# A change to a kernel

A Trainium2 kernel in raw Bass. Each change is traced through the code before it is run; then its result is given, and at the end why.

## The inputs

From the reference program:

~~~python
kernel_name = 'mk_lm_tower_d1_tok_ids1024_r4_bd65de'
~~~

The reference program's inputs, by name, type and shape:

~~~text
x: int32 [32, 128]
L0_tok_emb0: float32 [5000, 256]
L0_tok_emb1: float32 [10000, 64]
L0_tok_emb2: float32 [10000, 16]
L0_tok_emb3: float32 [7000, 4]
L0_tok_proj0: float32 [256, 256]
L0_tok_proj1: float32 [256, 64]
L0_tok_proj2: float32 [256, 16]
L0_tok_proj3: float32 [256, 4]
L0_attn_w1_w: float32 [256, 256]
L0_attn_w1_b: float32 [256]
L0_attn_v1_w: float32 [256, 256]
L0_attn_v1_b: float32 [256]
L0_attn_w2_w: float32 [256, 256]
L0_attn_w2_b: float32 [256]
L0_attn_conv_w: float32 [256, 1, 3]
L0_attn_A: float32 [256, 16]
L0_attn_B_ssm: float32 [256, 16]
L0_attn_C_ssm: float32 [256, 16]
L0_attn_D_ssm: float32 [256]
L0_ffn_t_emb: float32 [4, 256]
L0_ffn_sw1: float32 [256, 512]
L0_ffn_sb1: float32 [512]
L0_ffn_sw3: float32 [256, 512]
L0_ffn_sb3: float32 [512]
L0_ffn_sw2: float32 [512, 256]
L0_ffn_sb2: float32 [256]
L0_ffn_w1: float32 [8, 256, 256]
L0_ffn_b1: float32 [8, 256]
L0_ffn_w2: float32 [8, 256, 256]
L0_ffn_b2: float32 [8, 256]
~~~

## The kernel

This version passes the check below. Parts that the changes do not touch are left out, as marked.

~~~python
from contextlib import ExitStack
import concourse.bass as bass
from concourse import mybir
F32 = mybir.dt.float32
F32R = mybir.dt.float32r
F16 = mybir.dt.float16
I32 = mybir.dt.int32
ALU = mybir.AluOpType
ACT = mybir.ActivationFunctionType
AX_X = mybir.AxisListType.X
P = 128
BATCH, SEQ, D = 32, 128, 256
VOCAB = 32000
CAT = 384
KC = CAT // P
HALVES = D // P
RES = 8
GROUPS = BATCH * SEQ // (P * RES)
GTOK = P * RES
BLK = 512
STATES = 16
HS = 512
HR = 256
UNITS = 8
EMB_SCALE = float(D) ** 0.5
EPS = 1e-5
CH = 16
NQ = D // CH
TRIGHT, TLEFT = 4, 6
TRING = TRIGHT + TLEFT
YLEN = 256
PAIRS = CH // 2
HALF = SEQ // 2
C_W1B, C_V1B, C_CONV = 0, 2, 4
C_A, C_B, C_C, C_D = 10, 42, 74, 106
C_SB1, C_SB3, C_B1 = 108, 112, 116
NSMALL = 132
OLD, SHARED, NEW = range(3)
PLAN = [(OLD, 0, 0), (OLD, 1, 1), (SHARED, 0, 2), (SHARED, 1, 0), (SHARED, 2, 2), (SHARED, 3, 0), (NEW, 0, 2), (NEW, 1, 3)]
LEAD = 5
X1, V = range(2)
PROJ = [(X1, 0), (X1, 1), (V, 0), (X1, 2), (V, 1), (X1, 3), (V, 2), (V, 3)]
X1_AT = [PROJ.index((X1, g)) for g in range(4)]
def slot_of(r):
    return 3 * r % RES
def tower(nc, ids, table, small, rows, w_a, w_b, w_e, kernel_rows, h_rows, out):
    ctx = ExitStack()
    with ctx:
        _tower(nc, ctx, ids, table, small, rows, w_a, w_b, w_e, kernel_rows, h_rows, out)
def _tower(nc, ctx, ids, table, small, rows, w_a, w_b, w_e, kernel_rows, h_rows, out):
    def sem(name):
        return ctx.enter_context(nc.semaphore(name))
    def sb(stack, name, shape, dt, side):
        return stack.enter_context(nc.sbuf_tensor(name, shape, dt, side=side))
    R, L = "right", "left"
# ... lines 56 to 63 left out
    stat = sb(ctx, "stat", [P, 4, 6], F32, R)
    mv = sb(ctx, "mv", [P, 4, 2], F32, R)
    rstd = sb(ctx, "rstd", [P, 4], F32, R)
    shift = sb(ctx, "shift", [P, 4], F32, R)
    minus_half = sb(ctx, "minus_half", [P, 1], F32, R)
    zero = sb(ctx, "zero", [P, 1], F32, R)
# ... lines 70 to 78 left out
    raw_a = flat[:, raw_at:raw_at + (KC + 4) * D]
# ... lines 80 to 82 left out
    cat = sb(mem_a, "cat", [P, RES, CAT], F32, L)
# ... lines 84 to 89 left out
    hn = sb(mem_a, "hn", [P, 4, D], F32, L)
    h_ring = sb(mem_a, "h_ring", [P, 4, D], F32, L)
# ... lines 92 to 96 left out
    wv_hi = sb(mem_a, "wv_hi", [P, 2, HALVES, D], F32R, L)
    wv_lo = sb(mem_a, "wv_lo", [P, 2, HALVES, D], F32R, L)
# ... lines 99 to 123 left out
    h2nT_hi = sb(ctx, "h2nT_hi", [P, 2, HALVES, BLK], F32R, R)
    h2nT_lo = sb(ctx, "h2nT_lo", [P, 2, HALVES, BLK], F32R, R)
    hid_hi = sb(ctx, "hid_hi", [P, 4, BLK], F32R, R)
    hid_lo = sb(ctx, "hid_lo", [P, 4, BLK], F32R, R)
    act_out = sb(ctx, "act_out", [P, 4, BLK], F32, R)
    o_sb = sb(ctx, "o_sb", [P, 2, GROUPS, D], F32, R)
    ex_hi, ex_lo = [ex0_hi, ex1_hi], [ex0_lo, ex1_lo]
    ps = [ctx.enter_context(nc.psum_tensor(f"ps{i}", [P, BLK], F32)) for i in range(8)]
    CATP, EMBP, HNP, XP, MM = ps[0:2], ps[2:4], ps[4], ps[5], ps[6:8]
    ids_in = sem("ids_in")
    vec_in = sem("vec_in")
    wa_in = sem("wa_in")
    rows_in = sem("rows_in")
    first_row_in = sem("first_row_in")
    ident_step = sem("ident_step")
    half_set = sem("half_set")
    pad_zero = sem("pad_zero")
    row_zero = sem("row_zero")
    wa_hi = sem("wa_hi")
    wa_lo = sem("wa_lo")
    wv_lo_done = sem("wv_lo_done")
    abar_done = sem("abar_done")
    k_step = sem("k_step")
    k_pool = sem("k_pool")
    k_out = sem("k_out")
# ... lines 149 to 151 left out
    mask_step = sem("mask_step")
    gathered = [sem(f"gathered{r}") for r in range(RES)]
    cat_tr = sem("cat_tr")
    catT_hi_done = sem("catT_hi_done")
# ... lines 156 to 161 left out
    eps_done = sem("eps_done")
    rstd_done = sem("rstd_done")
    shift_done = sem("shift_done")
    hn_first = sem("hn_first")
    hn_done = sem("hn_done")
    hn_turned = sem("hn_turned")
    hnT_hi_done = sem("hnT_hi_done")
# ... lines 169 to 172 left out
    conv_left = sem("conv_left")
# ... lines 174 to 214 left out
    def f32(ap):
        return ap.bitcast(F32)
    def need(eng, signal, count, passed=None, value=1):
        if isinstance(count, int):
            if count > 0:
                eng.wait_ge(signal, count)
            return
        if passed is not None:
            eng.compute_val(count)
            eng.wait_ge(passed, value)
        eng.wait_ge(signal, count)
    def phase_a(i):
        def there(back):
            return 0 <= i - back < GROUPS if isinstance(i, int) else True
        out_ = []
        def add(name, back, index):
            if there(back):
                out_.append((name, i - back if back else i, index))
        def behind(name, r, lag, positions=range(RES)):
            at = (r - 3 - lag) % RES
            if at in positions:
                add(name, 1 if r >= 3 + lag else 2, positions.index(at))
        for r in range(RES):
            add("cat", 0, r)
            behind("out", r, 1)
            back, pair = (0, r - 3) if r >= 3 else (1, RES - 2)
            first_group = isinstance(i, int) and i == back
            def add_norm():
                if r % 2:
                    add("norm", back, pair)
                    add("norm", back, pair + 1)
            if not first_group:
                add_norm()
            add("emb", 0, r - 1) if r else add("emb", 1, RES - 1)
            add("stats", 0, r - 1) if r else add("stats", 1, RES - 1)
            add("aggr", 0, r - 1) if r else add("aggr", 1, RES - 1)
            if first_group:
                add_norm()
            behind("conv_left", r, 1, X1_AT)
            if r % 2 == 0:
                add("eps", 0, r - 2) if r else add("eps", 1, RES - 2)
            behind("conv_right", r, 1, X1_AT)
            if r in (0, 2):
                add("hn", 1, 2 + r // 2)
            if r in (4, 6):
                add("hn", 0, (r - 4) // 2)
            behind("x", r, 3, X1_AT)
            behind("silu", r, 2, X1_AT)
            add("mm", 2, 5 + r) if r < 3 else add("mm", 1, r - 3)
        return out_
    def need_hn(eng, i, r):
        if isinstance(i, int) and i <= 0:
            if i == 0:
                eng.wait_ge(hn_first, r + 1)
        else:
            need(eng, hn_done, RES * (i - 1) + r + 1)
    def run_phase_a(eng, tasks):
        def body(i):
            for name, group, index in phase_a(i):
                if name in tasks:
                    tasks[name](group, index)
        body(0)
        body(1)
        with eng.Fori(2, GROUPS) as i:
            body(i)
        body(GROUPS)
        body(GROUPS + 1)
    K_FIRST = 1 + 2 * 5 + 1
    BIAS_STEPS = 1 + 2 * RES
    def hn_bank():
        return HNP[:, :].rearrange("c (r h p) -> c h p r", r=2, h=HALVES)
    def hnT_at(t, i, pair):
        v = t[:, bass.ds(i & 1, 1), :, :].rearrange("c o h (p r) -> c (o h) p r", r=RES)
        return v[:, :, :, 2 * pair:2 * pair + 2]
    def x_bank():
        return XP[:, :].rearrange("u (b c) -> u c b", b=4)
    def x_at(t, i, u):
        k, half = u // 2, u % 2
        return t[:, half * P:(half + 1) * P, bass.ds(8 * i + 4 * k, 4)]
    def toep(q):
        slot = q % TRING
        return toep_r[:, slot, :, :, :, :] if slot < TRIGHT else toep_l[:, slot - TRIGHT, :, :, :, :]
    def y_part(q, bank, w):
        v = ps[2 * (q % 2) + bank][:, :].rearrange("t (c w b) -> t b w c", w=2, b=BATCH)
        return v[:, :, w, :]
    def y_at(q, bank):
        first = q * CH + bank * CH // 2
        return y_sb[:, :, first:first + CH // 2]
    def yt_bank(u):
        return ps[4 * (1 - u // 8) + u % 4]
    def tr2_bank(e, g):
        bank = ps[5 if isinstance(e, int) and e == 0 and g % 2 else 7]
        return bank[:, 0:D].rearrange("c (h p) -> c h p", h=HALVES)
    def w2_bank(e, g):
        return ps[(4, 5, 6, 3)[g] if isinstance(e, int) and e == 0 else 6]
    def z_cols(e, g):
        r = (3 * e) & (RES - 1)
        v = v_sb[:, :, g * GTOK:(g + 1) * GTOK].rearrange("c h (p r) -> c h r p", r=RES)
        return v[:, :, bass.ds(r, 1), :].rearrange("c h o p -> c h (o p)")
# ... lines 314 to 320 left out
    LO_BY = (1, 1, 0, 0, 0, 0, 0, 0, 1)
    PIECES = [(raws[n], his[n], los[n], piece_sem[n], 16, LO_BY[n], LO_BY[:n + 1].count(LO_BY[n]), sources[n])
# ... lines 323 to 325 left out
    def _(sp):
        sp.dma_start(x_ids[:, :, :], ids.rearrange("(g p r) -> p g r", p=P, r=RES)).then_inc(ids_in, 16)
        sp.dma_start(vec[:, :], small).then_inc(vec_in, 16)
        sp.dma_start(raw_a[:, 0:KC * D], w_a[:, 0:KC * D]).then_inc(wa_in, 16)
        def h_store(i, r):
            need(sp, h_done, RES * i + r + 1, ids_in, 16)
            sp.dma_start(h_rows[slot_of(r), :, bass.ds(i, 1), :].rearrange("p o c -> p (o c)"),
                         h_ring[:, r % 4, :]).then_inc(h_stored[r % 4], 16)
        def h_load(e, par):
            sp.dma_start(h_in[:, par, :, :],
                         h_rows[bass.ds(e, 1), :, :, :].rearrange("o p g c -> (o p) g c")).then_inc(h_back[par], 16)
        def toep_part(q, h, t):
            src = bass.AP(kernel_rows.tensor, q * PAIRS * 2 * YLEN + 2 * (h * HALF + t),
                          [[2, HALF], [2 * YLEN, PAIRS], [1, 2 * (SEQ - t)]])
            dst = toep(q)[h::2, :, t:, :, :].rearrange("p j t c w -> p j (t c w)").bitcast(F32)
            sp.dma_start(dst, src).then_inc(toep_in[q % TRING], 16)
        def toep_load(q):
            toep_part(q, 0, HALF if q >= TRING else 0)
            toep_part(q, 1, 0)
        def piece_in(n):
            raw, _, _, signal, _, _, _, src = PIECES[n]
            sp.dma_start(raw, src).then_inc(signal, 16)
        for r in range(RES):
            h_store(0, r)
            if r == 0:
                sp.dma_start(raw_a[:, KC * D:], w_a[:, KC * D:]).then_inc(wa_in, 16)
                piece_in(0)
        sp.dma_start(bias_row[:, 0:1, :], bass.AP(rows.tensor, D, [[0, P], [D, 1], [1, D]])).then_inc(rows_in, 16)
        sp.dma_start(bias_e[:, :, :], bass.AP(rows.tensor, 2 * D, [[0, P], [D, RES], [1, D]])).then_inc(rows_in, 16)
        for i in range(1, GROUPS - 1):
            for r in range(RES):
                h_store(i, r)
        last = GROUPS - 1
        h_store(last, 0)
        sp.wait_ge(k_out, 16)
        sp.wait_ge(wv_lo_done, 2)
        toep_load(0)
        toep_load(1)
# ... lines 364 to 391 left out
        def store(e, par):
            need(sp, o_done, GROUPS * e + GROUPS, ids_in, 16)
            r = (3 * e) & (RES - 1)
            dst = out.rearrange("(g p r) c -> r p g c", p=P, r=RES)
            sp.dma_start(dst[bass.ds(r, 1), :, :, :].rearrange("o p g c -> (o p) g c"),
                         o_sb[:, par, :, :]).then_inc(stored[par], 16)
        def piece_used(n):
            sp.wait_ge(w_lo_done[PIECES[n][5]], PIECES[n][6])
# ... lines 400 to 429 left out
    def _(pool):
        nc.gpsimd.memset(ident[:, :], 0.0).then_inc(ident_step, 1)
        nc.gpsimd.memset(zero[:, :], 0.0)
        nc.gpsimd.memset(minus_half[:, :], -0.5).then_inc(half_set, 1)
        nc.gpsimd.memset(x_pad[:, :, :, :], 0.0).then_inc(pad_zero, 1)
        nc.gpsimd.memset(k_row[:, :, :, :].rearrange("p n c w -> p (n c w)").bitcast(F32), 0.0).then_inc(row_zero, 1)
        def gather(i, r):
            n = RES * i + r
            if i:
                pool.wait_ge(cat_tr, n - RES + 1)
            else:
                pool.wait_ge(cat_zero, r + 1)
            if n == 0:
                pool.wait_ge(ids_in, 16)
            pool.indirect_dma_start(cat[:, r, :], None, table,
                                    bass.IndirectOffsetOnAxis(ap=x_ids[:, i, r:r + 1], axis=0),
                                    bounds_check=VOCAB - 1, oob_is_err=False).then_inc(gathered[r], 16)
        def power_pair(n, m):
            pool.wait_ge(eps_done, n // 2 + 1)
            nc.gpsimd.tensor_tensor(rstd[:, m:m + 2], rstd[:, m:m + 2], minus_half[:, :].broadcast_to([P, 2]),
                                    ALU.pow).then_inc(rstd_done, 2)
        def power_step(n, m, s_eps, s_rstd):
            need(pool, s_eps, n + 1, half_set)
            nc.gpsimd.tensor_tensor(rstd[:, m:m + 1], rstd[:, m:m + 1], minus_half[:, :], ALU.pow).then_inc(s_rstd, 1)
        k_steps = 0
        def k_link(ins):
            nonlocal k_steps
            k_steps += 1
            ins.then_inc(k_pool, 1)
        def double(k, first, n_states):
            n = 1 << k
            at = slice(first, first + n_states)
            by = abar[:, k, at].rearrange("p (s o) -> p s o", o=1).broadcast_to([P, n_states, n])
            k_link(nc.gpsimd.tensor_tensor(power[:, at, n:2 * n], power[:, at, 0:n], by, ALU.mult))
        def fold(half, first, width, keep):
            at = half * STATES + first
            k_link(nc.gpsimd.tensor_tensor(power[:, at:at + width, :], power[:, at:at + width, :],
                                           power[:, at + keep:at + keep + width, :], ALU.add))
        def kernel_step(n):
            halves = power[:, :, :].rearrange("p (h s) t -> p h s t", h=HALVES)
# ... lines 470 to 474 left out
            if n < 4:
                double(5, 8 * n, 8)
            elif n < 12:
                double(6, 4 * (n - 4), 4)
            elif n < 20:
                fold((n - 12) // 4, 2 * ((n - 12) % 4), 2, 8)
            elif n < 24:
                fold((n - 20) // 2, 2 * ((n - 20) % 2), 2, 4)
            elif n < 26:
                fold(n - 24, 0, 2, 2)
            elif n == 26:
                k_link(nc.gpsimd.tensor_tensor(k_sum[:, :, :], halves[:, :, 0, :], halves[:, :, 1, :], ALU.add))
            elif n == 27:
                k_link(nc.gpsimd.tensor_tensor(k_sum[:, :, 0], k_sum[:, :, 0], vec[:, C_D:C_D + 2], ALU.add))
            elif n == 28:
                pool.wait_ge(row_zero, 1)
                k_link(nc.gpsimd.tensor_copy(row_hi, k_sum[:, :, :]))
            else:
                k_link(nc.gpsimd.tensor_tensor(row_lo, k_sum[:, :, :], row_hi, ALU.subtract))
                pool.wait_ge(k_pool, k_steps)
                pool.dma_start(kernel_rows, k_row[:, :, :, :].rearrange("p n c w -> p (n c w)").bitcast(F32)
                               ).then_inc(k_out, 16)
        def piece_lo(n):
            src, hi, lo, _, _, _, _, _ = PIECES[n]
            pool.wait_ge(w_hi_done, n + 1)
            nc.gpsimd.tensor_tensor(lo, src, f32(hi), ALU.subtract).then_inc(w_lo_done[1], 1)
        def wv_part(m):
            pool.wait_ge(wa_hi, 2)
            nc.gpsimd.tensor_tensor(wv_lo[:, m, :, :].rearrange("p k n -> p (k n)"),
                                    raw_a[:, (KC + 2 * m) * D:(KC + 2 * m + 2) * D],
                                    f32(wv_hi[:, m, :, :].rearrange("p k n -> p (k n)")),
                                    ALU.subtract).then_inc(wv_lo_done, 1)
        def group(i):
            for r in range(RES):
                if i == GROUPS - 1 and r == 0:
                    piece_lo(0)
                if i == 1 and r == 0:
                    wv_part(0)
                    wv_part(1)
                if r % 2 == 0 and (r or i):
                    power_pair(RES * i + r - 2, (r - 2) % 4)
                if r + LEAD < RES:
                    gather(i, r + LEAD)
                elif i + 1 < GROUPS:
                    gather(i + 1, r + LEAD - RES)
                if i == 1 and r or i == 2:
                    kernel_step(2 * (RES * (i - 1) + r) - 2)
                    kernel_step(2 * (RES * (i - 1) + r) - 1)
        gather(0, 0)
        pool.wait_ge(ident_step, 1)
        nc.gpsimd.affine_select(out=ident[:, :], in_=ident[:, :], compare_op=ALU.not_equal, fill=1.0, base=0,
                                pattern=[[-1, P]], channel_multiplier=1).then_inc(ident_step, 1)
        for r in range(1, LEAD):
            gather(0, r)
        for i in range(GROUPS):
# ... lines 530 to 532 left out
        def link(ins):
            nonlocal steps
            steps += 1
            ins.then_inc(bias_step, 1)
            pool.wait_ge(bias_step, steps)
        pool.wait_ge(bias_scaled, 5)
        pool.wait_ge(ssm_done, 1)
        link(nc.gpsimd.tensor_copy(bias_row[:, 1, :], bias_e[:, RES - 1, :]))
        for e in range(RES - 1, -1, -1):
            before = bias_e[:, e - 1, :] if e else bias_row[:, 1, :]
            link(nc.gpsimd.tensor_tensor(bias_e[:, e, :], bias_e[:, e, :], before, ALU.add))
            link(nc.gpsimd.tensor_tensor(bias_e[:, e, :], bias_e[:, e, :], bias_row[:, 0, :], ALU.add))
        assert steps == BIAS_STEPS
        def expert_in(n, par):
            x = (n + (RES - 1)) & (RES - 1)
            pool.dma_start(stage[:, 2 * par:2 * par + 2, :],
                           w_e[bass.ds(x, 1), :, :, :].rearrange("o p k n -> (o p) k n")).then_inc(ex_in[par], 16)
        def expert_split(n, par, times):
            to = 1 - par
            need(pool, ex_in[par], 16 * times - 16, half_set)
            nc.gpsimd.tensor_copy(ex_hi[to][:, :, :], stage[:, 2 * par:2 * par + 2, :]).then_inc(ex_hi_done, 1)
            need(pool, ex_hi_done, n - 1, half_set)
            nc.gpsimd.tensor_tensor(ex_lo[to][:, :, :], stage[:, 2 * par:2 * par + 2, :], f32(ex_hi[to][:, :, :]),
                                    ALU.subtract).then_inc(ex_done, 1)
            need(pool, ex_done, n - 1, half_set)
        def mixer_lo(e, g):
            need(pool, zc_hi_done, GROUPS * e + g + 1, half_set)
            nc.gpsimd.tensor_tensor(zc_lo[:, g, :, :], z_cols(e, g), f32(zc_hi[:, g, :, :]),
                                    ALU.subtract).then_inc(zc_lo_done, 1)
        def mixer_bias(e, par, g):
            need(pool, h2n_done, GROUPS * e + g + 1, half_set)
            at = h2_sb[:, par, g, :]
            nc.gpsimd.tensor_tensor(at, at, bias_e[:, bass.ds(e, 1), :].rearrange("p o c -> p (o c)"),
                                    ALU.add).then_inc(h2_biased, 1)
        def mixer_1():
            mixer_lo(1, 0)
# ... lines 569 to 584 left out
        def mixer(e, par, times):
            mixer_lo(e, 0)
            mixer_lo(e, 1)
            for g in range(GROUPS):
                power_step(GROUPS * e + g, g, eps2_done, rstd2_done)
                if g == GROUPS - 1 and times is not None:
                    add_w2_bias(1 - par, times)
                mixer_bias(e, par, g)
                if g + 2 < GROUPS:
                    mixer_lo(e, g + 2)
        def add_w2_bias(par, times, row=w2_bias):
            need(pool, h_back[par], 16 * times, half_set)
            at = h_in[:, par, :, :]
            nc.gpsimd.tensor_tensor(at, at, row[:, :, :].broadcast_to([P, GROUPS, D]), ALU.add).then_inc(h_biased, 1)
        def slot(e, par, times, load=True, bias=True):
            if isinstance(e, int) and e == 0:
                mixer_1()
            else:
                mixer(e + 1, 1 - par, times if bias else None)
            if load:
                expert_in(e + 3, 1 - par)
            need(pool, l2_done, UNITS * e + 2, half_set)
            expert_split(e + 2, par, times)
# ... lines 608 to 625 left out
    def _(act):
        act.wait_ge(vec_in, 16)
        nc.scalar.activation(abar[:, 0, :], vec[:, C_A:C_A + 32], ACT.Sigmoid).then_inc(abar_done, 1)
        act.wait_ge(half_set, 1)
        nc.scalar.activation(warm_out[:, 0:1], zero[:, :], ACT.Silu)
        act.wait_ge(wa_in, 16)
        nc.scalar.copy(proj_hi[:, :, :].rearrange("p k n -> p (k n)"), raw_a[:, 0:KC * D]).then_inc(wa_hi, 1)
        def piece_hi(n):
            src, hi, _, signal, count, _, _, _ = PIECES[n]
            act.wait_ge(signal, count)
            nc.scalar.copy(hi, src).then_inc(w_hi_done, 1)
        def cat_hi(i, r):
            n = RES * i + r
            need(act, cat_tr, n + 1)
            nc.scalar.copy(catT_hi[:, r % 2, :, :].rearrange("p k n -> p (k n)"), CATP[r % 2][:, 0:CAT]).then_inc(catT_hi_done, 1)
            if isinstance(i, int) and i == 1 and r >= 4:
                if r == 4:
                    act.wait_ge(rows_in, 32)
                    nc.scalar.mul(bias_row[:, 0, :], bias_row[:, 0, :], 0.5).then_inc(bias_scaled, 1)
                at = bias_e[:, 2 * r - 8:2 * r - 6, :]
                nc.scalar.mul(at, at, 0.25).then_inc(bias_scaled, 1)
                if r == RES - 1:
                    piece_hi(0)
        def h_out(i, r):
            n = RES * i + r
            need(act, emb_done, n + 1)
            uses = 2 * i + r // 4
            need(act, h_stored[r % 4], 16 * uses)
            need_hn(act, i - 1 if r < 4 else i, (r - 4) % RES)
            if isinstance(i, int) and n == 0:
                act.wait_ge(mask_step, 2)
            in_vocab = mask[:, bass.ds(i, 1), r:r + 1].rearrange("p o r -> p (o r)")
            nc.scalar.activation(h_ring[:, r % 4, :], EMBP[r % 2][:, 0:D], ACT.Identity, scale=in_vocab).then_inc(h_done, 1)
        def norm(i, r):
            if not isinstance(i, int) or i:
                return
            act.wait_ge(shift_done, r + 1)
            need(act, hn_turned, r // 2 - 1)
            nc.scalar.activation(hn[:, r % 4, :], h_ring[:, r % 4, :], ACT.Identity, bias=shift[:, r % 4:r % 4 + 1],
                                 scale=rstd[:, r % 4:r % 4 + 1]).then_inc(hn_first, 1)
            if r == 5:
                act.wait_ge(wa_in, 32)
                nc.scalar.copy(wv_hi[:, :, :, :].rearrange("p a k n -> p (a k n)"), raw_a[:, KC * D:]).then_inc(wa_hi, 1)
        def hn_hi(i, pair):
            need(act, hn_turned, 4 * i + pair + 1)
            nc.scalar.copy(hnT_at(hnT_hi, i, pair), hn_bank()).then_inc(hnT_hi_done, 1)
        def x_hi_part(i, u, last_one=False):
            if isinstance(i, int) and i == GROUPS - 1 and u == 3 and not last_one:
                return
            need(act, x_turned, 4 * i + u + 1)
            nc.scalar.copy(x_at(x_hi, i, u), x_bank()).then_inc(x_hi_done, 1)
        def out_(i, at):
            kind, g = PROJ[at]
            need(act, mm_done, 8 * i + at + 1)
            k, half = g // 2, g % 2
            if kind == X1:
                need(act, sil_done, 4 * i + g - 1)
                src = MM[at % 2][:, :].rearrange("p (b t) -> p b t", t=SEQ)
                nc.scalar.activation(x_mid[:, g % 2, :, :], src, ACT.Identity, bias=mid_bias[:, half:half + 1],
                                     scale=vec[:, C_CONV + 3 * half + 1:C_CONV + 3 * half + 2])
                nc.scalar.activation(x_pad[:, g % 2, :, 1:SEQ + 1], src, ACT.Identity,
                                     bias=vec[:, C_W1B + half:C_W1B + half + 1]).then_inc(mm_evac, 1)
            else:
                dst = v_sb[:, half, bass.ds(i * GTOK + k * BLK, BLK)]
                nc.scalar.activation(dst, MM[at % 2][:, :], ACT.Silu,
                                     bias=vec[:, C_V1B + half:C_V1B + half + 1]).then_inc(mm_evac, 1)
        def silu(i, g):
            need(act, conv_done, 4 * i + g + 1)
            by_half = x_sil[:, g, :, :].rearrange("c b (k h) -> c b h k", h=2)
            mid = x_mid[:, g % 2, :, :].rearrange("c b (h k) -> c b h k", h=2)
            nc.scalar.activation(by_half[:, :, ::-1, ::-1], mid, ACT.Silu).then_inc(sil_done, 1)
        act.wait_ge(pad_zero, 1)
        run_phase_a(act, {"cat": cat_hi, "emb": h_out, "norm": norm, "hn": hn_hi, "x": x_hi_part, "out": out_, "silu": silu})
        for q in range(NQ):
            if q == 0:
                act.wait_ge(x_turned, 4 * GROUPS)
            for bank in range(2):
                act.wait_ge(ssm_done, 2 * q + bank + 1)
                nc.scalar.copy(y_at(q, bank), y_part(q, bank, 1)).then_inc(y_low, 1)
            if q == 1:
                x_hi_part(GROUPS - 1, 3, last_one=True)
        def zc(e, g):
            n = GROUPS * e + g
            if isinstance(e, int) and e == 0:
                act.wait_ge(z_done, 8 + 2 * g + 2)
            need(act, w2_done, n - 3)
            nc.scalar.copy(zc_hi[:, g, :, :], z_cols(e, g)).then_inc(zc_hi_done, 1)
        def turn2_hi(e, par, g):
            need(act, tr2_done, GROUPS * e + g + 1)
            nc.scalar.copy(h2nT_hi[:, par, :, g * P:(g + 1) * P], tr2_bank(e, g)).then_inc(h2nT_hi_done, 1)
        def activate(e, n):
            kind, j, bank = PLAN[n]
            need(act, up_done, UNITS * e + n + 1)
            if kind == SHARED:
                nc.scalar.activation(act_out[:, n % 4, :], ps[bank][:, :], ACT.Silu,
                                     bias=vec[:, C_SB1 + j:C_SB1 + j + 1]).then_inc(act_done, 1)
            else:
                x = (e + (RES - 1)) & (RES - 1) if kind == OLD else e
                nc.scalar.activation(act_out[:, n % 4, :], ps[bank][:, :], ACT.Gelu,
                                     bias=vec[:, bass.ds(C_B1 + 2 * x + j, 1)]).then_inc(act_done, 1)
        def hidden_hi(e, n):
            kind, j, bank = PLAN[n]
            if kind == SHARED:
                need(act, gated, 4 * e + j + 1)
            else:
                need(act, act_done, UNITS * e + n + 1)
            nc.scalar.mul(hid_hi[:, n % 4, :], act_out[:, n % 4, :], 0.5 if kind == SHARED else 0.25).then_inc(hid_hi_done, 1)
        def slot(e, par, ahead, before):
# ... lines 734 to 762 left out
    def _(dve):
        for r in range(RES):
            nc.vector.memset(cat[:, r, :], 0.0).then_inc(cat_zero, 1)
        steps = 0
        def link(ins):
            nonlocal steps
            steps += 1
            ins.then_inc(k_step, 1)
            dve.wait_ge(k_step, steps)
        dve.wait_ge(ids_in, 16)
        all_ids = x_ids[:, :, :].rearrange("p g r -> p (g r)")
        all_mask = mask[:, :, :].rearrange("p g r -> p (g r)")
        nc.vector.tensor_scalar(all_mask, all_ids, float(VOCAB), EMB_SCALE, ALU.is_lt, ALU.mult).then_inc(mask_step, 1)
        dve.wait_ge(mask_step, 1)
        nc.vector.scalar_tensor_tensor(all_mask, all_ids, 0.0, all_mask, ALU.is_ge, ALU.mult).then_inc(mask_step, 1)
        dve.wait_ge(vec_in, 16)
        for half in range(HALVES):
            nc.vector.tensor_tensor(mid_bias[:, half:half + 1], vec[:, C_W1B + half:C_W1B + half + 1],
                                    vec[:, C_CONV + 3 * half + 1:C_CONV + 3 * half + 2], ALU.mult)
        link(nc.vector.tensor_tensor(power[:, :, 0], vec[:, C_B:C_B + 32], vec[:, C_C:C_C + 32], ALU.mult))
        dve.wait_ge(abar_done, 1)
        def square(k):
            link(nc.vector.tensor_tensor(abar[:, k + 1, :], abar[:, k, :], abar[:, k, :], ALU.mult))
        def double(k):
            n = 1 << k
            by = abar[:, k, :].rearrange("p (s o) -> p s o", o=1).broadcast_to([P, HALVES * STATES, n])
            link(nc.vector.tensor_tensor(power[:, :, n:2 * n], power[:, :, 0:n], by, ALU.mult))
            square(k)
        def last_square():
            square(5)
            assert steps == K_FIRST
        double(0)
        double(1)
        dve.wait_ge(wa_hi, 1)
        nc.vector.tensor_tensor(proj_lo[:, :, :].rearrange("p k n -> p (k n)"), raw_a[:, 0:KC * D],
                                f32(proj_hi[:, :, :].rearrange("p k n -> p (k n)")), ALU.subtract).then_inc(wa_lo, 1)
        beside_cat = {0: lambda: double(2), 1: lambda: double(3), 2: lambda: double(4), 3: last_square}
        def cat_lo(i, r):
            need(dve, catT_hi_done, RES * i + r + 1)
            nc.vector.tensor_tensor(catT_lo[:, r % 2, :, :].rearrange("p k n -> p (k n)"), CATP[r % 2][:, 0:CAT],
                                    f32(catT_hi[:, r % 2, :, :].rearrange("p k n -> p (k n)")),
                                    ALU.subtract).then_inc(catT_lo_done, 1)
            if isinstance(i, int) and RES * i + r in beside_cat:
                beside_cat[r]()
        def bn_stats(src, m, s_stats):
            nc.vector.bn_stats(stat[:, m, :], src).then_inc(s_stats, 1)
        def bn_aggr(n, m, s_stats, s_aggr):
            need(dve, s_stats, n + 1, pad_zero)
            nc.vector.bn_aggr(mv[:, m, :], stat[:, m, :]).then_inc(s_aggr, 1)
        def add_eps(n, m, s_aggr, s_eps):
            need(dve, s_aggr, n + 1)
            nc.vector.tensor_scalar(rstd[:, m:m + 1], mv[:, m, 1:2], EPS, None, ALU.add).then_inc(s_eps, 1)
        def normalize(n, src, dst, m, s_rstd, s_out):
            need(dve, s_rstd, n + 1)
            nc.vector.tensor_scalar(dst, src, mv[:, m, 0:1], rstd[:, m:m + 1], ALU.subtract, ALU.mult).then_inc(s_out, 1)
        def stats(i, r):
            n = RES * i + r
            need(dve, h_done, n + 1, pad_zero)
            bn_stats(h_ring[:, r % 4, :], r % 4, stats_done)
        def aggr(i, r):
            bn_aggr(RES * i + r, r % 4, stats_done, aggr_done)
        def eps(i, r):
            m = r % 4
            need(dve, aggr_done, RES * i + r + 2)
            nc.vector.tensor_scalar(rstd[:, m:m + 2], mv[:, m:m + 2, 1], EPS, None, ALU.add).then_inc(eps_done, 1)
        def norm(i, r):
            n = RES * i + r
            m = r % 4
            if isinstance(i, int) and i == 0:
                dve.wait_ge(rstd_done, n + 1)
                nc.vector.scalar_tensor_tensor(shift[:, m:m + 1], mv[:, m, 0:1], -1.0, rstd[:, m:m + 1], ALU.mult,
                                               ALU.mult).then_inc(shift_done, 1)
            else:
                normalize(n, h_ring[:, m, :], hn[:, m, :], m, rstd_done, hn_done)
        def hn_lo(i, pair):
            need(dve, hnT_hi_done, 4 * i + pair + 1)
            nc.vector.tensor_tensor(hnT_at(hnT_lo, i, pair), hn_bank(), f32(hnT_at(hnT_hi, i, pair)),
                                    ALU.subtract).then_inc(hnT_lo_done, 1)
        def x_lo_part(i, u, last_one=False):
            if isinstance(i, int) and i == GROUPS - 1 and u == 3 and not last_one:
                return
            need(dve, x_hi_done, 4 * i + u + 1)
            nc.vector.tensor_tensor(x_at(x_lo, i, u), x_bank(), x_at(x_hi, i, u), ALU.subtract).then_inc(x_lo_done, 1)
        def conv_before(i, g):
            c = C_CONV + 3 * (g % 2)
            need(dve, mm_evac, 8 * i + X1_AT[g] + 1)
            nc.vector.scalar_tensor_tensor(x_mid[:, g % 2, :, :], x_pad[:, g % 2, :, 0:SEQ], vec[:, c:c + 1],
                                           x_mid[:, g % 2, :, :], ALU.mult, ALU.add).then_inc(conv_left, 1)
        def conv_after(i, g):
            c = C_CONV + 3 * (g % 2)
            need(dve, conv_left, 4 * i + g + 1)
            nc.vector.scalar_tensor_tensor(x_mid[:, g % 2, :, :], x_pad[:, g % 2, :, 2:SEQ + 2], vec[:, c + 2:c + 3],
                                           x_mid[:, g % 2, :, :], ALU.mult, ALU.add).then_inc(conv_done, 1)
        run_phase_a(dve, {"cat": cat_lo, "stats": stats, "norm": norm, "aggr": aggr, "conv_left": conv_before, "eps": eps,
                            "conv_right": conv_after, "hn": hn_lo, "x": x_lo_part})
        def piece_lo(n):
            src, hi, lo, _, _, _, _, _ = PIECES[n]
            dve.wait_ge(w_hi_done, n + 1)
            nc.vector.tensor_tensor(lo, src, f32(hi), ALU.subtract).then_inc(w_lo_done[0], 1)
        def z_part(u):
            half, k = u // 8, u % 8
            dve.wait_ge(yt_filled, u + 1)
            at = v_sb[:, half, k * BLK:(k + 1) * BLK]
            nc.vector.tensor_tensor(at, yt_bank(u)[:, :], at, ALU.mult).then_inc(z_done, 1)
        for q in range(NQ):
            for bank in range(2):
                dve.wait_ge(y_low, 2 * q + bank + 1)
                nc.vector.tensor_tensor(y_at(q, bank), y_part(q, bank, 0), y_at(q, bank), ALU.add).then_inc(y_done, 1)
            if q == 1:
                x_lo_part(GROUPS - 1, 3, last_one=True)
            if q > NQ // 2:
                z_part(q - NQ // 2 - 1)
        z_part(NQ // 2 - 1)
        def mixer_out(e, par, g):
            n = GROUPS * e + g
            need(dve, w2_done, n + 1)
            need(dve, h_biased, e + 1)
            if g == 0:
                need(dve, o_done, GROUPS * (e - 1))
            at = h2_sb[:, par, g, :]
            nc.vector.tensor_tensor(at, w2_bank(e, g)[:, 0:D], h_in[:, par, g, :], ALU.add).then_inc(h2_done, 1)
            need(dve, h2_done, n + 1, pad_zero)
            bn_stats(at, g, stats2_done)
        def mixer_stats(e, g):
            n = GROUPS * e + g
            bn_aggr(n, g, stats2_done, aggr2_done)
            add_eps(n, g, aggr2_done, eps2_done)
        def mixer_norm(e, par, g):
            normalize(GROUPS * e + g, h2_sb[:, par, g, :], h2n[:, g, :], g, rstd2_done, h2n_done)
        def turn2_lo(e, par, g):
            need(dve, h2nT_hi_done, GROUPS * e + g + 1)
            nc.vector.tensor_tensor(h2nT_lo[:, par, :, g * P:(g + 1) * P], tr2_bank(e, g),
                                    f32(h2nT_hi[:, par, :, g * P:(g + 1) * P]), ALU.subtract).then_inc(h2nT_lo_done, 1)
        def gate(e, n):
            kind, j, bank = PLAN[n]
            if kind == SHARED:
                need(dve, act_done, UNITS * e + n + 1)
                nc.vector.scalar_tensor_tensor(act_out[:, n % 4, :], ps[bank + 1][:, :], vec[:, C_SB3 + j:C_SB3 + j + 1],
                                               act_out[:, n % 4, :], ALU.add, ALU.mult).then_inc(gated, 1)
        def hidden_lo(e, n):
            kind, j, bank = PLAN[n]
            need(dve, hid_hi_done, UNITS * e + n + 1)
            nc.vector.scalar_tensor_tensor(hid_lo[:, n % 4, :], act_out[:, n % 4, :], 0.5 if kind == SHARED else 0.25,
                                           f32(hid_hi[:, n % 4, :]), ALU.mult, ALU.subtract).then_inc(hid_lo_done, 1)
        def finish(e, par, times):
            last_slot = isinstance(e, int) and e == RES - 1
# ... lines 909 to 914 left out
            for g in range(GROUPS):
                if last_slot and g == 2:
                    dve.wait_ge(l2_done, UNITS * RES)
                nc.vector.tensor_tensor(o_sb[:, par, g, :], ps[4 + g // 2][:, (g % 2) * D:(g % 2 + 1) * D],
                                        h2_sb[:, par, g, :], ALU.add).then_inc(o_done, 1)
        def slot(e, par, ahead, before, times=0):
            for n in range(UNITS):
# ... lines 922 to 957 left out
    def _(pe):
        def three(out_, hi, lo, rhs_hi, rhs_lo, start, stop, shared_bank=False):
            kw = {"skip_group_check": True} if shared_bank else {}
            nc.tensor.matmul(out_, hi, rhs_hi, start=start, stop=False, **kw)
            nc.tensor.matmul(out_, hi, rhs_lo, start=False, stop=False, **kw)
            return nc.tensor.matmul(out_, lo, rhs_hi, start=False, stop=stop, **kw)
        def cat_turn(i, r):
            need(pe, gathered[r], 16 * (i + 1))
            need(pe, catT_lo_done, RES * i + r - 1)
            for k in range(KC):
                last = nc.tensor.transpose(CATP[r % 2][:, k * P:(k + 1) * P], cat[:, r, k * P:(k + 1) * P], ident[:, :])
            last.then_inc(cat_tr, 1)
        def embed(i, r):
            n = RES * i + r
            need(pe, catT_lo_done, n + 1)
            need(pe, h_done, n - 1)
            if isinstance(i, int) and n == 0:
                pe.wait_ge(wa_lo, 1)
            for k in range(KC):
                last = three(EMBP[r % 2][:, 0:D], catT_hi[:, r % 2, k, :], catT_lo[:, r % 2, k, :],
                             proj_hi[:, k, :], proj_lo[:, k, :], k == 0, k == KC - 1)
            last.then_inc(emb_done, 1)
        def hn_turn(i, pair):
            need_hn(pe, i, 2 * pair + 1)
            need(pe, hnT_lo_done, 4 * i + pair)
            for r in range(2):
                for half in range(HALVES):
                    at = (r * HALVES + half) * P
                    last = nc.tensor.transpose(HNP[:, at:at + P], hn[:, (2 * pair + r) % 4, half * P:(half + 1) * P],
                                               ident[:, :])
            last.then_inc(hn_turned, 1)
        def x_turn(i, u, last_one=False):
            if isinstance(i, int) and i == GROUPS - 1 and u == 3 and not last_one:
                return
            need(pe, sil_done, 4 * i + u + 1)
            need(pe, x_lo_done, 4 * i + u)
            for b in range(4):
                last = nc.tensor.transpose(XP[:, b * P:(b + 1) * P], x_sil[:, u, b, :], ident[:, :])
            last.then_inc(x_turned, 1)
        def project(i, at):
# ... lines 998 to 1001 left out
            if isinstance(i, int) and i == 0 and at == 0:
                pe.wait_ge(wv_lo_done, 2)
            for kk in range(HALVES):
                x_parts = [t[:, bass.ds(i & 1, 1), kk, k * BLK:(k + 1) * BLK].rearrange("p o n -> p (o n)")
# ... lines 1006 to 1011 left out
        def y_turn(u):
            half, k = u // 8, u % 8
            if k >= 4:
                pe.wait_ge(z_done, u - 3)
            for b in range(4):
                last = nc.tensor.transpose(yt_bank(u)[:, b * P:(b + 1) * P],
                                           y_sb[:, 4 * k + b, half * P:(half + 1) * P], ident[:, :])
            last.then_inc(yt_filled, 1)
# ... lines 1020 to 1045 left out
        def keep_awake(times):
            for _ in range(times):
                nc.tensor.matmul(ps[2][:, :], w2_hi[:, 0, 0:P], w2_hi[:, :, :], start=True, stop=True)
        def mixer_mm(e, g):
            n = GROUPS * e + g
            need(pe, zc_lo_done, n + 1)
            if not isinstance(e, int) or e:
                need(pe, h2_done, n)
            for k in range(HALVES):
                last = three(w2_bank(e, g)[:, 0:D], zc_hi[:, g, k, :], zc_lo[:, g, k, :],
                             w2_hi[:, k, :], w2_lo[:, k, :], k == 0, k == HALVES - 1)
            last.then_inc(w2_done, 1)
        def mixer_turn(e, g):
            n = GROUPS * e + g
            need(pe, h2n_done, n + 1)
            if isinstance(e, int) and e == 0:
                need(pe, h2nT_lo_done, g - 1)
                need(pe, h2_done, 2)
            else:
                need(pe, h2nT_lo_done, n)
            for half in range(HALVES):
                last = nc.tensor.transpose(tr2_bank(e, g)[:, half, :], h2n[:, g, half * P:(half + 1) * P],
                                           ident[:, :])
            last.then_inc(tr2_done, 1)
        def free_banks(e, n):
            acts, gates = {0: (0, None), 1: (None, 0), 2: (0, None), 3: (2, None), 4: (3, 1), 5: (4, 2), 6: (5, None),
                           7: (None, 3)}[n]
            if acts is not None:
                need(pe, act_done, UNITS * e + acts)
            if gates is not None:
                need(pe, gated, 4 * e + gates)
        def hidden(e, par, n):
# ... lines 1078 to 1092 left out
            last.then_inc(up_done, 1)
        def second(e, par, n):
            kind, j, bank = PLAN[n]
            need(pe, hid_lo_done, UNITS * e + n + 1)
# ... lines 1097 to 1144 left out
def kernel(**inputs):
# ... lines 1146 to 1150 left out
    def tiles(w):
        k, n = w.shape
        return np.ascontiguousarray(w.reshape(k // P, P, n).transpose(1, 0, 2).reshape(P, -1))
    def cols(v):
        v = v.reshape(-1, P, v.size // v.shape[0] if v.ndim > 1 else 1)
        return v.transpose(1, 0, 2).reshape(P, -1)
    def pairs(v):
        return v.reshape(P, -1)
# ... lines 1159 to 1171 left out
    w_a = np.concatenate([tiles(proj), tiles(a["L0_attn_w1_w"].T), tiles(a["L0_attn_v1_w"].T)], axis=1)
# ... lines 1173 to 1178 left out
    args = [nc.dram_tensor(f"{k}_dram", v.shape, mb.dt.from_np(v.dtype), kind="ExternalInput").ap()
            for k, v in arrays.items()]
    scratch = nc.dram_tensor("kernel_rows_dram", (P, 2 * YLEN), F32, kind="Internal").ap()
    h_rows = nc.dram_tensor("h_rows_dram", (RES, P, GROUPS, D), F32, kind="Internal").ap()
    out = nc.dram_tensor("out_dram", (BATCH * SEQ, D), F32, kind="ExternalOutput").ap()
# ... lines 1184 to 1187 left out
~~~

## The check

Each version is built for the chip and then run in the instruction-level simulator with its race detector on. The run must end, and the outputs must be finite and agree with the reference within bounds. A version can fail by a data race, a semaphore race, a deadlock, NaN or inf, wrong values, a read of memory that it has not written, or a refusal by the build. The simulator fills memory that was never written with NaN and refuses most reads of bytes that still belong to an earlier tile. The race detector takes semaphore waits and drains, with what follows from them, as order. Queue order serves between TensorE's matmuls and transposes, except in the row-tile case below; on another engine it does not order a compute instruction's write after an earlier compute instruction's read, whatever the distance. It also counts as data races, when nothing orders them, two engines on one PSUM bank and 32-partition quadrant, reads included; two matmuls from different row tiles of one tiling mode into one bank and quadrant; and two Pool instructions in which different Q7 cores both read or both write the same 16 partitions, the cores being counted from each operand's start partition. A wait on an engine's compute instruction covers its earlier compute instructions. Most reads of SBUF or PSUM bytes last written under another tensor's name are refused, padding included.

## Change 1, to the kernel above

~~~diff
--- before.py
+++ after.py
@@ -37,7 +37,7 @@
 NSMALL = 132
 OLD, SHARED, NEW = range(3)
 PLAN = [(OLD, 0, 0), (OLD, 1, 1), (SHARED, 0, 2), (SHARED, 1, 0), (SHARED, 2, 2), (SHARED, 3, 0), (NEW, 0, 2), (NEW, 1, 3)]
-LEAD = 5
+LEAD = 6
 X1, V = range(2)
 PROJ = [(X1, 0), (X1, 1), (V, 0), (X1, 2), (V, 1), (X1, 3), (V, 2), (V, 3)]
 X1_AT = [PROJ.index((X1, g)) for g in range(4)]
@@ -133,6 +133,7 @@
     ids_in = sem("ids_in")
     vec_in = sem("vec_in")
     wa_in = sem("wa_in")
+    wa2_in = sem("wa2_in")
     rows_in = sem("rows_in")
     first_row_in = sem("first_row_in")
     ident_step = sem("ident_step")
@@ -234,30 +235,48 @@
             at = (r - 3 - lag) % RES
             if at in positions:
                 add(name, 1 if r >= 3 + lag else 2, positions.index(at))
+        first = isinstance(i, int) and i == 0
+        second = isinstance(i, int) and i == 1
         for r in range(RES):
             add("cat", 0, r)
             behind("out", r, 1)
+            ramp = first or second and r < 3
+            if first and r == 6 or second and r in (0, 2):
+                out_.append(("hn_lo", 0, 0 if first else 1 + r // 2))
+            early = r - 4 if first else 4
+            split_norm = ramp and r % 2 == 0 and (r >= 4 or second and r == 0)
+            if split_norm:
+                out_.append(("norm_act", 0, early))
             back, pair = (0, r - 3) if r >= 3 else (1, RES - 2)
-            first_group = isinstance(i, int) and i == back
-            def add_norm():
-                if r % 2:
-                    add("norm", back, pair)
-                    add("norm", back, pair + 1)
-            if not first_group:
-                add_norm()
+            if not ramp and r % 2:
+                add("norm", back, pair)
+                add("norm", back, pair + 1)
             add("emb", 0, r - 1) if r else add("emb", 1, RES - 1)
             add("stats", 0, r - 1) if r else add("stats", 1, RES - 1)
             add("aggr", 0, r - 1) if r else add("aggr", 1, RES - 1)
-            if first_group:
-                add_norm()
+            if split_norm:
+                out_.append(("norm_act", 0, early + 1))
+            if ramp and r % 2:
+                add("shift", back, pair)
+                add("shift", back, pair + 1)
             behind("conv_left", r, 1, X1_AT)
             if r % 2 == 0:
                 add("eps", 0, r - 2) if r else add("eps", 1, RES - 2)
             behind("conv_right", r, 1, X1_AT)
-            if r in (0, 2):
+            if first and r in (5, 7) or second and r in (1, 2):
+                pair = (r - 5) // 2 if first else 1 + r
+                out_.append(("hn", 0, pair))
+                if pair == 2:
+                    out_.append(("norm_act", 0, 6))
+                    out_.append(("norm_act", 0, 7))
+                if pair == 3:
+                    out_.append(("hn_lo", 0, 3))
+            elif not first and r in (4, 6):
+                add("hn", 0, (r - 4) // 2)
+                add("hn_lo", 0, (r - 4) // 2)
+            elif not first and not second and r in (0, 2):
                 add("hn", 1, 2 + r // 2)
-            if r in (4, 6):
-                add("hn", 0, (r - 4) // 2)
+                add("hn_lo", 1, 2 + r // 2)
             behind("x", r, 3, X1_AT)
             behind("silu", r, 2, X1_AT)
             add("mm", 2, 5 + r) if r < 3 else add("mm", 1, r - 3)
@@ -345,10 +364,11 @@
         def piece_in(n):
             raw, _, _, signal, _, _, _, src = PIECES[n]
             sp.dma_start(raw, src).then_inc(signal, 16)
+        sp.wait_ge(gathered[0], 16)
+        sp.dma_start(raw_a[:, KC * D:], w_a[:, KC * D:]).then_inc(wa2_in, 16)
         for r in range(RES):
             h_store(0, r)
             if r == 0:
-                sp.dma_start(raw_a[:, KC * D:], w_a[:, KC * D:]).then_inc(wa_in, 16)
                 piece_in(0)
         sp.dma_start(bias_row[:, 0:1, :], bass.AP(rows.tensor, D, [[0, P], [D, 1], [1, D]])).then_inc(rows_in, 16)
         sp.dma_start(bias_e[:, :, :], bass.AP(rows.tensor, 2 * D, [[0, P], [D, RES], [1, D]])).then_inc(rows_in, 16)
@@ -498,19 +518,10 @@
             src, hi, lo, _, _, _, _, _ = PIECES[n]
             pool.wait_ge(w_hi_done, n + 1)
             nc.gpsimd.tensor_tensor(lo, src, f32(hi), ALU.subtract).then_inc(w_lo_done[1], 1)
-        def wv_part(m):
-            pool.wait_ge(wa_hi, 2)
-            nc.gpsimd.tensor_tensor(wv_lo[:, m, :, :].rearrange("p k n -> p (k n)"),
-                                    raw_a[:, (KC + 2 * m) * D:(KC + 2 * m + 2) * D],
-                                    f32(wv_hi[:, m, :, :].rearrange("p k n -> p (k n)")),
-                                    ALU.subtract).then_inc(wv_lo_done, 1)
         def group(i):
             for r in range(RES):
                 if i == GROUPS - 1 and r == 0:
                     piece_lo(0)
-                if i == 1 and r == 0:
-                    wv_part(0)
-                    wv_part(1)
                 if r % 2 == 0 and (r or i):
                     power_pair(RES * i + r - 2, (r - 2) % 4)
                 if r + LEAD < RES:
@@ -638,6 +649,9 @@
             n = RES * i + r
             need(act, cat_tr, n + 1)
             nc.scalar.copy(catT_hi[:, r % 2, :, :].rearrange("p k n -> p (k n)"), CATP[r % 2][:, 0:CAT]).then_inc(catT_hi_done, 1)
+            if isinstance(i, int) and i == 0 and r == 1:
+                act.wait_ge(wa2_in, 16)
+                nc.scalar.copy(wv_hi[:, :, :, :].rearrange("p a k n -> p (a k n)"), raw_a[:, KC * D:]).then_inc(wa_hi, 1)
             if isinstance(i, int) and i == 1 and r >= 4:
                 if r == 4:
                     act.wait_ge(rows_in, 32)
@@ -657,15 +671,10 @@
             in_vocab = mask[:, bass.ds(i, 1), r:r + 1].rearrange("p o r -> p (o r)")
             nc.scalar.activation(h_ring[:, r % 4, :], EMBP[r % 2][:, 0:D], ACT.Identity, scale=in_vocab).then_inc(h_done, 1)
         def norm(i, r):
-            if not isinstance(i, int) or i:
-                return
             act.wait_ge(shift_done, r + 1)
             need(act, hn_turned, r // 2 - 1)
             nc.scalar.activation(hn[:, r % 4, :], h_ring[:, r % 4, :], ACT.Identity, bias=shift[:, r % 4:r % 4 + 1],
                                  scale=rstd[:, r % 4:r % 4 + 1]).then_inc(hn_first, 1)
-            if r == 5:
-                act.wait_ge(wa_in, 32)
-                nc.scalar.copy(wv_hi[:, :, :, :].rearrange("p a k n -> p (a k n)"), raw_a[:, KC * D:]).then_inc(wa_hi, 1)
         def hn_hi(i, pair):
             need(act, hn_turned, 4 * i + pair + 1)
             nc.scalar.copy(hnT_at(hnT_hi, i, pair), hn_bank()).then_inc(hnT_hi_done, 1)
@@ -695,7 +704,7 @@
             mid = x_mid[:, g % 2, :, :].rearrange("c b (h k) -> c b h k", h=2)
             nc.scalar.activation(by_half[:, :, ::-1, ::-1], mid, ACT.Silu).then_inc(sil_done, 1)
         act.wait_ge(pad_zero, 1)
-        run_phase_a(act, {"cat": cat_hi, "emb": h_out, "norm": norm, "hn": hn_hi, "x": x_hi_part, "out": out_, "silu": silu})
+        run_phase_a(act, {"cat": cat_hi, "emb": h_out, "norm_act": norm, "hn": hn_hi, "x": x_hi_part, "out": out_, "silu": silu})
         for q in range(NQ):
             if q == 0:
                 act.wait_ge(x_turned, 4 * GROUPS)
@@ -796,14 +805,26 @@
         dve.wait_ge(wa_hi, 1)
         nc.vector.tensor_tensor(proj_lo[:, :, :].rearrange("p k n -> p (k n)"), raw_a[:, 0:KC * D],
                                 f32(proj_hi[:, :, :].rearrange("p k n -> p (k n)")), ALU.subtract).then_inc(wa_lo, 1)
-        beside_cat = {0: lambda: double(2), 1: lambda: double(3), 2: lambda: double(4), 3: last_square}
+        def wv_part(m):
+            dve.wait_ge(wa_hi, 2)
+            nc.vector.tensor_tensor(wv_lo[:, m, :, :].rearrange("p k n -> p (k n)"),
+                                    raw_a[:, (KC + 2 * m) * D:(KC + 2 * m + 2) * D],
+                                    f32(wv_hi[:, m, :, :].rearrange("p k n -> p (k n)")),
+                                    ALU.subtract).then_inc(wv_lo_done, 1)
+        def beside_cat(r):
+            if r < 3:
+                double(2 + r)
+            if r in (1, 2):
+                wv_part(r - 1)
+            if r == 3:
+                last_square()
         def cat_lo(i, r):
             need(dve, catT_hi_done, RES * i + r + 1)
             nc.vector.tensor_tensor(catT_lo[:, r % 2, :, :].rearrange("p k n -> p (k n)"), CATP[r % 2][:, 0:CAT],
                                     f32(catT_hi[:, r % 2, :, :].rearrange("p k n -> p (k n)")),
                                     ALU.subtract).then_inc(catT_lo_done, 1)
-            if isinstance(i, int) and RES * i + r in beside_cat:
-                beside_cat[r]()
+            if isinstance(i, int) and i == 0:
+                beside_cat(r)
         def bn_stats(src, m, s_stats):
             nc.vector.bn_stats(stat[:, m, :], src).then_inc(s_stats, 1)
         def bn_aggr(n, m, s_stats, s_aggr):
@@ -825,15 +846,14 @@
             m = r % 4
             need(dve, aggr_done, RES * i + r + 2)
             nc.vector.tensor_scalar(rstd[:, m:m + 2], mv[:, m:m + 2, 1], EPS, None, ALU.add).then_inc(eps_done, 1)
+        def shift_of(i, r):
+            m = r % 4
+            dve.wait_ge(rstd_done, r + 1)
+            nc.vector.scalar_tensor_tensor(shift[:, m:m + 1], mv[:, m, 0:1], -1.0, rstd[:, m:m + 1], ALU.mult,
+                                           ALU.mult).then_inc(shift_done, 1)
         def norm(i, r):
-            n = RES * i + r
             m = r % 4
-            if isinstance(i, int) and i == 0:
-                dve.wait_ge(rstd_done, n + 1)
-                nc.vector.scalar_tensor_tensor(shift[:, m:m + 1], mv[:, m, 0:1], -1.0, rstd[:, m:m + 1], ALU.mult,
-                                               ALU.mult).then_inc(shift_done, 1)
-            else:
-                normalize(n, h_ring[:, m, :], hn[:, m, :], m, rstd_done, hn_done)
+            normalize(RES * i + r, h_ring[:, m, :], hn[:, m, :], m, rstd_done, hn_done)
         def hn_lo(i, pair):
             need(dve, hnT_hi_done, 4 * i + pair + 1)
             nc.vector.tensor_tensor(hnT_at(hnT_lo, i, pair), hn_bank(), f32(hnT_at(hnT_hi, i, pair)),
@@ -853,8 +873,8 @@
             need(dve, conv_left, 4 * i + g + 1)
             nc.vector.scalar_tensor_tensor(x_mid[:, g % 2, :, :], x_pad[:, g % 2, :, 2:SEQ + 2], vec[:, c + 2:c + 3],
                                            x_mid[:, g % 2, :, :], ALU.mult, ALU.add).then_inc(conv_done, 1)
-        run_phase_a(dve, {"cat": cat_lo, "stats": stats, "norm": norm, "aggr": aggr, "conv_left": conv_before, "eps": eps,
-                            "conv_right": conv_after, "hn": hn_lo, "x": x_lo_part})
+        run_phase_a(dve, {"cat": cat_lo, "stats": stats, "shift": shift_of, "norm": norm, "aggr": aggr, "conv_left": conv_before, "eps": eps,
+                            "conv_right": conv_after, "hn_lo": hn_lo, "x": x_lo_part})
         def piece_lo(n):
             src, hi, lo, _, _, _, _, _ = PIECES[n]
             dve.wait_ge(w_hi_done, n + 1)
~~~

### Trace

1. Hunks in order.
- `LEAD` 5→6: gather lookahead over the eight `cat` slots.
- New semaphore `wa2_in`.
- `phase_a`: for groups 0 and 1, separate tasks `norm_act` (Scalar), `shift` and `norm` (Vector), `hn` and `hn_lo`. Buffers: `hn`, `h_ring`, `mv`, `rstd`, `shift`, `HNP` (ps[4]).
- SP: the second `w_a` load moves up behind `gathered[0]`.
- Pool loses `wv_part`.
- Scalar copies `wv_hi` in `cat_hi(0,1)`; its `norm` loses the guard and the old copy.
- Vector gains `wv_part` in `beside_cat(1)` and `(2)`; `norm` is split into `shift_of` and `norm`; `hn` becomes `hn_lo`.

2. Lookahead. Before the loop, gathers 0..5 are issued; group 0 issues (0,6), (0,7), then (1,0) at r=2. At the last trip, i=3 issues (3,6) and (3,7) and nothing more, so every gather appears once. `gather(1,0)` waits `cat_tr` ≥ 1, which means slot 0 was transposed. Can this block Pool ahead of `power_pair`? At global slot N, `power_pair(N-2)` stands behind gather N+5, which waits `cat_tr` ≥ N-2, that is transpose N-3. Its wait on `catT_lo_done` needs only rows through N-5 split. At N=2 the gathers ahead are still group 0. No cycle arises here.

3. `wa2_in`. SP issues three unconditional loads, then waits `gathered[0]` ≥ 16. That gather needs `cat_zero` (Vector's first instructions) and `ids_in` (SP's first load), so it arrives. Could the wait at 16 be met by mixed increments? `gather(1,0)` is issued only after `cat_tr` ≥ 1, and `cat_turn(0,0)` waits `gathered[0]` for 16, so the first sixteen are all from gather 0. The Trainium skill's DMA page says only the full 16 means the data landed, and that two DMAs in flight on one semaphore can mix; `wa_in` now has one printed load and `wa2_in` one, so neither mixes.

4. `wv_hi` and `wv_lo`. `cat_hi(0,1)` waits `wa2_in` ≥ 16, then increments `wa_hi` to 2. The first `wa_hi` increment is earlier on the same Scalar queue. Vector runs `cat_lo(0,1)`, `double(3)`, `wv_part(0)`, with `dve.wait_ge(wa_hi, 2)`. Scalar needs nothing of Vector's for this copy beyond row 0's split. `wv_lo_done` reaches 2, and `project` waits for 2, as does SP before `toep_load(0)`. All operands are SBUF, the same form as `proj_lo`, so legal. The memory behind `flat` is defined in left-out lines. The load moves earlier, but the end of the reads is still carried by `wv_lo_done`.

5. Vector's `k_step` count: 1 + 2·5 + 1 = 12 = `K_FIRST`. `beside_cat(r)` does doubles 2, 3, 4 at r=0..2 and `last_square` at 3; r=4..7 do nothing.

6. Task coverage for group 0.
- `eps`: 0 at r=2, 2 at r=4, 4 at r=6, 6 at (1, r=0).
- `shift`: 0,1 at r=3; 2,3 at r=5; 4,5 at r=7; 6,7 at (1, r=1).
- `norm_act`: 0,1 at r=4; 2,3 at r=6; 4,5 at (1, r=0); 6,7 at (1, r=1).
- `hn`: pairs 0 and 1 at r=5 and 7; pairs 2 and 3 at (1, r=1) and (1, r=2).
- `hn_lo`: 0 at r=6; 1 at (1, r=0); 2 and 3 at (1, r=2).

Group 1's `norm` starts at (1, r=3), and its `hn` and `hn_lo` at r=4 and 6, then r=0 and 2 of the `Fori` body. Nothing is doubled or lost; i=4 yields only `norm(3,6)`, `norm(3,7)` and the remaining tails.

7. Does Scalar deadlock on its own `hn_first`? `h_out(0,4)` at r=5 needs 1: `norm_act` 0 and 1 ran at r=4. `h_out(0,5)` at r=6 needs 2. `h_out(0,6)` needs 3, and `norm_act` 2 and 3 ran at r=6. `h_out(0,7)` at (1,0) needs 4. `h_out(1,0)` needs 5, with `norm_act` 4 in the slot before. `h_out(1,1)` needs 6; `h_out(1,2)` at r=3 needs 7; `h_out(1,3)` needs 8, by which time 8 are done. `h_out(1,4)` goes to `hn_done` ≥ 1 from Vector's r=3. All are satisfied by earlier work.

8. Cross-engine waits. `norm_act 0` at r=4 waits `shift_done` 1: Vector's r=3, after `stats` 2, which needs only `h_out(0,2)` at Scalar's r=3. `norm_act 2` at r=6 waits shift 2 at Vector's r=5, behind `stats` 4, so `h_out(0,4)` at Scalar's r=5. `norm_act 6` at (1,1) needs shift 6, behind `stats(1,0)`, whose `h_out(1,0)` precedes it in that slot; `power_pair(6)` is Pool's N=8.

The PE task table is left out. With `hn` at its `phase_a` place, `hn_turn(0,0)` waits `hn_first` 2 (r=4). `hn_turn(0,1)` at r=7 waits `hnT_lo_done` 1, from `hn_lo` at Vector's r=6, fed by `hn_hi` at r=5. `hn_turn(0,2)` at (1,1) waits 2, from Vector's (1,0). `hn_turn(0,3)` waits `hnT_lo_done` 3, from `hn_lo(0,2)` early in (1,2), and `hn_first` 8. The chain always moves forward.

9. Overwrites.
- `hn`: `norm_act 4` waits `hn_turned` ≥ 1, `norm_act 6` waits 2. Vector's `norm` has no such wait. `norm(1,0)` overwrites hn[0], last read by `hn_turn(0,2)`; does anything order that? `hn_lo(0,2)` at (1,2) waited `hnT_hi_done` 3, and `hn_hi` waited `hn_turned` 3. `norm(1,2)` at r=5 likewise follows `hn_lo(0,3)`; `norm(1,4)` at r=7 follows `hn_lo(1,0)` at r=4.
- `rstd`: `eps(n)` waits `aggr_done` n+2, hence `h_out(n+1)`, hence `hn_first` ≥ n-2, covering `norm_act(n-3)`.
- `shift` and `mv`: the same chain runs `hn_first` → `shift_done` → `rstd_done` → `aggr_done`, so slots four rows back are finished; `stat` too.

10. Bank ps[4]. Scalar's `hn_hi` waits `hn_turned`, Vector's `hn_lo` waits `hnT_hi_done`, and PE's next turn waits `hnT_lo_done` 4i+pair. The skill's PSUM page says any two engines on one bank and quadrant collide, reads included; these three semaphores keep one user at a time.

11. Lost waits. Pool's `wa_hi` ≥ 2 and Scalar's `wa_in` ≥ 32 go with their blocks; no printed wait remains on a count that is no longer reached. A remaining `wa_in` 32 in left-out lines cannot be ruled out, but nothing printed suggests it.

12. No fault was found. The riskiest access is Vector's `norm(1,0)` writing `hn` over rows that Scalar wrote and PE reads; `need(dve, hnT_hi_done, 4 * i + pair + 1)` in `hn_lo(0,2)` closes it. The rest of the risk is in the unseen PE order and the placement of `flat`. The forecast is a pass.

Verdict before the run: it passes the check (chance of passing: 83 in 100).

### Result

The version passed the check. It also gave the right result on a Trainium2 chip.

## Why change 1 passed

A near version failed with a semaphore race:

~~~text
SemaphoreRace: SP (I-56) increments semaphore 102:wa_in from 16 to 32 and is not ordered after Activation (I-915)'s wait for it >= 16, which can be met by SP (I-54) (incremented it to 16) and also by this update: on hardware the wait may pass after either.
~~~

From that version to this one:

~~~diff
--- before.py
+++ after.py
@@ -134,4 +134,5 @@
     vec_in = sem("vec_in")
     wa_in = sem("wa_in")
+    wa2_in = sem("wa2_in")
     rows_in = sem("rows_in")
     first_row_in = sem("first_row_in")
@@ -365,5 +366,5 @@
             sp.dma_start(raw, src).then_inc(signal, 16)
         sp.wait_ge(gathered[0], 16)
-        sp.dma_start(raw_a[:, KC * D:], w_a[:, KC * D:]).then_inc(wa_in, 16)
+        sp.dma_start(raw_a[:, KC * D:], w_a[:, KC * D:]).then_inc(wa2_in, 16)
         for r in range(RES):
             h_store(0, r)
@@ -650,5 +651,5 @@
             nc.scalar.copy(catT_hi[:, r % 2, :, :].rearrange("p k n -> p (k n)"), CATP[r % 2][:, 0:CAT]).then_inc(catT_hi_done, 1)
             if isinstance(i, int) and i == 0 and r == 1:
-                act.wait_ge(wa_in, 32)
+                act.wait_ge(wa2_in, 16)
                 nc.scalar.copy(wv_hi[:, :, :, :].rearrange("p a k n -> p (a k n)"), raw_a[:, KC * D:]).then_inc(wa_hi, 1)
             if isinstance(i, int) and i == 1 and r >= 4:
~~~

The place that could most easily have broken is the early second `w_a` load. In the kernel before the change it was issued after `h_store(0, 0)`. That store waits for `h_done` ≥ 1, and Scalar raises `h_done` after its own `act.wait_ge(wa_in, 16)`, so the second increment of `wa_in` came after that wait.

The change puts the load behind `sp.wait_ge(gathered[0], 16)`. That gather needs `cat_zero` and `ids_in`, and nothing from Scalar's `wa_in` wait. The near version still used `.then_inc(wa_in, 16)` here. Its message says exactly this: SP I-56 takes `wa_in` from 16 to 32 and is not ordered after Activation I-915's wait for 16, which I-54 or this update can meet.

Here `.then_inc(wa2_in, 16)` and `act.wait_ge(wa2_in, 16)` leave each semaphore one printed load and a full count of 16. The deciding rule, that different increments must not be able to meet one wait, is in the message. The Trainium skill's DMA page gives the hardware ground: with two DMAs in flight on one semaphore, the later one's engine completions can fill the earlier one's count. The near version on a chip: not run; `proj_hi` could likely have been copied from data not yet landed.

The trace in hindsight. Step 3 decided it: one printed load on each of `wa_in` and `wa2_in`, each waited at its full 16. It did not say what had ordered the shared semaphore before the change.

Step 4 is false where it says "Scalar needs nothing of Vector's for this copy beyond row 0's split". `cat_turn(0,1)` needs `catT_lo_done` ≥ 0, so no split is required. What it needs of Vector is the `cat_zero` memsets, through the gathers. The conclusion stands.

Steps 8 and 12 leaned on the unprinted PE task order, steps 4 and 12 on the unprinted layout of `flat`, and step 11 on no unseen `wa_in` wait for 32. The simulator pass settles these doubts for the check, and the chip run gave the right result.

To carry over. When a DMA that shares a completion semaphore with an earlier DMA is issued sooner, and a consumer waits for the earlier count alone, check that its new position still follows the consumer's wait for the earlier count or the earlier DMA's completion, or that each load has its own semaphore.
